# A change to a kernel

A Trainium2 kernel in Tile for eight cores. Each change is traced through the code before it is run; then its result is given, and at the end why.

## The inputs

From the reference program:

~~~python
kernel_name = 'mk_adaln_d1_jaxref_r4_9f0040'
_drawn_inputs = setup_float32
def setup_float32(seed: int=0):
    np.random.seed(seed)
    _w = jnp.asarray
    def _L0_attn_setup():
        import jax, jax.numpy as jnp
        import numpy as np
        D_INNER = 256
        STATE = 16
        DT_RANK = 64
        def _combine(carry, nxt):
            a1, b1 = carry
            a2, b2 = nxt
            return (a1 * a2, a2 * b1 + b2)
        key = jax.random.key(0)
        k_u, k_x, k_dt, k_b = jax.random.split(key, 4)
        u = jax.random.normal(k_u, (2, 512, D_INNER), dtype=jnp.float32)
        A_log = jnp.broadcast_to(jnp.log(jnp.arange(1, STATE + 1, dtype=jnp.float32))[None, :], (D_INNER, STATE))
        W_x = jax.random.normal(k_x, (DT_RANK + 2 * STATE, D_INNER), dtype=jnp.float32) * 0.02
        W_dt = jax.random.normal(k_dt, (D_INNER, DT_RANK), dtype=jnp.float32) * 0.02
        dt_init = jnp.exp(jax.random.uniform(k_b, (D_INNER,), dtype=jnp.float32) * (np.log(0.1) - np.log(0.001)) + np.log(0.001))
        b_dt = dt_init + jnp.log(-jnp.expm1(-dt_init))
        D_param = jnp.ones((D_INNER,), dtype=jnp.float32)
        return {'u': u, 'A_log': A_log, 'W_x': W_x, 'W_dt': W_dt, 'b_dt': b_dt, 'D_param': D_param}
    _L0_attn_in = _L0_attn_setup()
    def _L0_ffn_setup():
        import jax, jax.numpy as jnp
        import numpy as np
        TOP_K = 2
        key = jax.random.key(0)
        k1, k2, k3 = jax.random.split(key, 3)
        B, S, H, E = (4, 512, 256, 8)
        hidden_states = jax.random.normal(k1, (B, S, H), dtype=jnp.float32)
        Wg = jax.random.normal(k2, (H, E), dtype=jnp.float32) * H ** (-0.5)
        We = jax.random.normal(k3, (E, H, H), dtype=jnp.float32) * H ** (-0.5)
        be = jnp.zeros((E, H), dtype=jnp.float32)
        return {'hidden_states': hidden_states, 'Wg': Wg, 'We': We, 'be': be}
    _L0_ffn_in = _L0_ffn_setup()
    _L0_c = _w((lambda *s: np.random.randn(*s).astype(np.float32) * 0.05)(8, 256))
    _L0_wmod = _w((lambda *s: np.random.randn(*s).astype(np.float32) * 0.05)(256, 6 * 256) * 256 ** (-0.5))
    _d = {'L0_attn_u': _L0_attn_in['u'], 'L0_attn_A_log': _L0_attn_in['A_log'], 'L0_attn_W_x': _L0_attn_in['W_x'], 'L0_attn_W_dt': _L0_attn_in['W_dt'], 'L0_attn_b_dt': _L0_attn_in['b_dt'], 'L0_attn_D_param': _L0_attn_in['D_param'], 'L0_ffn_Wg': _L0_ffn_in['Wg'], 'L0_ffn_We': _L0_ffn_in['We'], 'L0_ffn_be': _L0_ffn_in['be'], 'L0_c': _L0_c, 'L0_wmod': _L0_wmod}
    _x0 = _d['L0_attn_u']
    _d['L0_attn_u'] = jax.random.normal(jax.random.fold_in(jax.random.key(0), 1), (8, 1024, 256), dtype=_x0.dtype)
    del _x0
    return _d
def setup_float32(seed=0):
    import zlib
    import numpy as np
    out = dict(_drawn_inputs(seed))
    spreads = {'L0_attn_D_param': (1.0, 0.2), 'L0_ffn_be': (0.0, 0.448)}
    factors = {'L0_attn_A_log': 8.0, 'L0_attn_W_x': 5.976, 'L0_attn_W_dt': 8.0, 'L0_attn_b_dt': 7.774}
    for name, (base, spread) in spreads.items():
        noise = np.random.default_rng([zlib.crc32(name.encode()), seed]).standard_normal(out[name].shape)
        drawn = base * np.exp(spread * noise) if base else spread * noise
        out[name] = jnp.asarray(drawn.astype(out[name].dtype))
    for name, factor in factors.items():
        out[name] = (out[name] * factor).astype(out[name].dtype)
    return out
def setup_inputs():
    return {k: jnp.asarray(v).astype(jnp.bfloat16) for k, v in setup_float32(0).items()}
~~~

## The kernel

This version passes the check below.

~~~python
import concourse.bass as bass
import concourse.tile as tile
from concourse import mybir
F32 = mybir.dt.float32
BF = mybir.dt.bfloat16
A = mybir.ActivationFunctionType
O = mybir.AluOpType
PSUM = bass.MemoryType.PSUM
L, D, N, E = 1024, 256, 16, 8
NB = L // 128
CH = 256
NCH = L // CH
def input_shard_spec():
    return {
        "L0_attn_u": (("core_a", "core_b", "hbm"), None, None),
        "L0_c": (("core_a", "core_b", "hbm"), None),
    }
def kernel(tc, ins, outs):
    nc = tc.nc
    out = outs[0]
    V, G, S, T = nc.vector, nc.gpsimd, nc.scalar, nc.tensor
    u_d = ins["L0_attn_u"]
    dbl_dram = nc.dram_tensor("dbl_scratch", [32, L], BF)
    with (
        tc.tile_pool(name="const", bufs=1) as cp,
        tc.tile_pool(name="work", bufs=2) as wp,
        tc.tile_pool(name="wk1", bufs=1) as w1,
        tc.tile_pool(name="small", bufs=4) as sp,
        tc.tile_pool(name="pmm", bufs=3, space=PSUM) as pmm,
        tc.tile_pool(name="pacc", bufs=2, space=PSUM) as pacc,
        tc.tile_pool(name="pex", bufs=3, space=PSUM) as pex,
    ):
        ccol = cp.tile([128, 2], BF, name="ccol")
        nc.sync.dma_start(ccol[:], ins["L0_c"][0, :].rearrange("(k p) -> p k", p=128))
        x = cp.tile([128, NB, D], BF, name="x")
        nc.sync.dma_start(x[:], u_d[0, :, :].rearrange("(c p) d -> p c d", p=128))
        wmod = cp.tile([128, 2, 6 * D], BF, name="wmod")
        nc.scalar.dma_start(wmod[:], ins["L0_wmod"][:, :].rearrange("(k p) m -> p k m", p=128))
        wx = cp.tile([96, D], BF, name="wx")
        nc.sync.dma_start(wx[:], ins["L0_attn_W_x"][:, :])
        wdt = cp.tile([128, 2, 64], BF, name="wdt")
        nc.sync.dma_start(wdt[:], ins["L0_attn_W_dt"][:, :].rearrange("(k p) r -> p k r", p=128))
        bdt = cp.tile([128, 2], BF, name="bdt")
        nc.sync.dma_start(bdt[:], ins["L0_attn_b_dt"][:].rearrange("(k p) -> p k", p=128))
        dpar = cp.tile([128, 2], BF, name="dpar")
        nc.sync.dma_start(dpar[:], ins["L0_attn_D_param"][:].rearrange("(k p) -> p k", p=128))
        alog = cp.tile([128, 2, N], BF, name="alog")
        nc.sync.dma_start(alog[:], ins["L0_attn_A_log"][:, :].rearrange("(k p) n -> p k n", p=128))
        wg = cp.tile([128, 2, E], BF, name="wg")
        nc.scalar.dma_start(wg[:], ins["L0_ffn_Wg"][:, :].rearrange("(k p) e -> p k e", p=128))
        we = cp.tile([128, 2, E, D], BF, name="we")
        for k in range(2):
            nc.scalar.dma_start(
                we[:, k], ins["L0_ffn_We"][:, k * 128:(k + 1) * 128, :].rearrange("e p m -> p e m"))
        be = cp.tile([1, E, D], BF, name="be")
        nc.scalar.dma_start(be[:], ins["L0_ffn_be"][:, :].rearrange("(o e) m -> o e m", o=1))
        ones = cp.tile([128, 128], BF, name="ones")
        G.memset(ones[:], 1.0)
        ident = cp.tile([128, 128], BF, name="ident")
        G.affine_select(ident[:], ones[:], pattern=[[-1, 128]], compare_op=O.is_equal, fill=0.0,
                        base=0, channel_multiplier=1)
        eps = cp.tile([128, 1], F32, name="eps")
        V.memset(eps[:], 1e-5)
        sig = cp.tile([128, 2], F32, name="sig")
        S.activation(sig[:], ccol[:], A.Exp, scale=-1.0)
        V.tensor_scalar(sig[:], sig[:], 1.0, None, op0=O.add)
        V.reciprocal(sig[:], sig[:])
        sil = cp.tile([128, 2], F32, name="sil")
        V.tensor_tensor(sil[:], sig[:], ccol[:], op=O.mult)
        shl = cp.tile([128, 2, 2], BF, name="shl")
        V.tensor_copy(shl[:, :, 0], sil[:])
        V.tensor_tensor(shl[:, :, 1], sil[:], shl[:, :, 0], op=O.subtract)
        pm = pmm.tile([128, 10, 2], F32, name="pm", tag="pmm")
        for j in range(10):
            for k in range(2):
                T.matmul(pm[:, j, :], lhsT=wmod[:, k, j * 128:(j + 1) * 128], rhs=shl[:, k, :],
                         start=(k == 0), stop=(k == 1))
        mod2 = cp.tile([128, 10, 2], F32, name="mod2")
        V.tensor_copy(mod2[:], pm[:])
        mod = cp.tile([128, 5, 2], F32, name="mod")
        V.tensor_tensor(mod[:].rearrange("p a b -> p (a b)"), mod2[:, :, 0], mod2[:, :, 1], op=O.add)
        sa, sb = mod[:, 0], mod[:, 3]
        ca1 = cp.tile([128, 2], F32, name="ca1")
        V.tensor_scalar(ca1[:], mod[:, 1], 1.0, None, op0=O.add)
        cb1 = cp.tile([128, 2], F32, name="cb1")
        V.tensor_scalar(cb1[:], mod[:, 4], 1.0, None, op0=O.add)
        def clamp(dst, src, shape, nm):
            sg = cp.tile(shape, F32, name="sg" + nm)
            V.tensor_scalar(sg[:], src, 0.0, 2.0, op0=O.is_ge, op1=O.mult)
            V.tensor_scalar(sg[:], sg[:], -1.0, None, op0=O.add)
            ab = cp.tile(shape, F32, name="ab" + nm)
            V.tensor_tensor(ab[:], sg[:], src, op=O.mult)
            V.tensor_scalar(ab[:], ab[:], 0.25, None, op0=O.max)
            V.tensor_tensor(dst, ab[:], sg[:], op=O.mult)
        ga = cp.tile([128, 2], F32, name="ga")
        clamp(ga[:], mod[:, 2], [128, 2], "a")
        gaD = cp.tile([128, 2], F32, name="gaD")
        V.tensor_tensor(gaD[:], ga[:], dpar[:], op=O.mult)
        srep = cp.tile([128, 2, 2, 128], BF, name="srep")
        for k in range(2):
            for i in range(2):
                V.tensor_scalar(srep[:, k, i, :], ones[:], shl[:, k, i:i + 1], None, op0=O.mult)
        pg = pmm.tile([128, D], F32, name="pg", tag="pmm")
        for q in range(4):
            T.matmul(pg[:], lhsT=srep[:, q // 2, q % 2, :], rhs=wmod[:, q // 2, 5 * D:6 * D],
                     start=(q == 0), stop=(q == 3))
        gbm = cp.tile([128, D], F32, name="gbm")
        V.tensor_copy(gbm[:], pg[:])
        gb = cp.tile([128, D], F32, name="gb")
        clamp(gb[:], gbm[:], [128, D], "b")
        dga = cp.tile([128, 2, 128], BF, name="dga")
        dgD = cp.tile([128, 2, 128], BF, name="dgD")
        for k in range(2):
            V.tensor_scalar(dga[:, k], ident[:], ga[:, k:k + 1], None, op0=O.mult)
            V.tensor_scalar(dgD[:, k], ident[:], gaD[:, k:k + 1], None, op0=O.mult)
        weg = cp.tile([128, 2, E, D], BF, name="weg")
        for k in range(2):
            G.tensor_tensor(weg[:, k], we[:, k], gb[:, None, :].to_broadcast([128, E, D]), op=O.mult)
        sbb = cp.tile([128, 2], BF, name="sbb")
        V.tensor_copy(sbb[:], sb)
        beg = cp.tile([1, E, D], BF, name="beg")
        G.tensor_tensor(beg[:], be[:], gb[0:1, None, :].to_broadcast([1, E, D]), op=O.mult)
        brow = cp.tile([1, E, D], BF, name="brow")
        for g in range(4):
            pb = pex.tile([128, 2, D], F32, name="pb", tag="pex")
            for k in range(2):
                T.matmul(pb[0:1], lhsT=sbb[:, k:k + 1], rhs=weg[:, k, 2 * g:2 * g + 2, :],
                         start=(k == 0), stop=False)
            T.matmul(pb[0:1], lhsT=ones[0:1, 0:1], rhs=beg[0:1, 2 * g:2 * g + 2, :], start=False, stop=True)
            S.activation(brow[0:1, 2 * g:2 * g + 2, :], pb[0:1], A.Copy)
        plb = pmm.tile([1, E], F32, name="plb", tag="pmm")
        for k in range(2):
            T.matmul(plb[:], lhsT=sbb[:, k:k + 1], rhs=wg[:, k, :], start=(k == 0), stop=(k == 1))
        lbrow = cp.tile([1, E], BF, name="lbrow")
        V.tensor_copy(lbrow[:], plb[:])
        wes = cp.tile([128, 2, E, D], BF, name="wes")
        wgs = cp.tile([128, 2, E], BF, name="wgs")
        for k in range(2):
            G.tensor_scalar(wes[:, k].rearrange("p e m -> p (e m)"), weg[:, k].rearrange("p e m -> p (e m)"),
                            cb1[:, k:k + 1], 1.0, op0=O.mult, op1=O.mult)
            G.tensor_scalar(wgs[:, k], wg[:, k], cb1[:, k:k + 1], 1.0, op0=O.mult, op1=O.mult)
        An = cp.tile([128, 2, N], F32, name="An")
        S.activation(An[:], alog[:], A.Exp)
        V.tensor_scalar(An[:], An[:], -1.0, None, op0=O.mult)
        bdtf = cp.tile([128, 2], F32, name="bdtf")
        V.tensor_copy(bdtf[:], bdt[:])
        wxT = cp.tile([128, 2, 96], BF, name="wxT")
        wdtT = cp.tile([64, 2, 128], BF, name="wdtT")
        for k in range(2):
            pt = pmm.tile([128, 128], BF, name="ptw", tag="pmm")
            T.transpose(pt[:, :96], wx[:, k * 128:(k + 1) * 128], ident[:96, :96])
            V.tensor_copy(wxT[:, k], pt[:, :96])
            pt2 = pmm.tile([128, 128], BF, name="ptw2", tag="pmm")
            T.transpose(pt2[:64, :], wdt[:, k], ident[:])
            V.tensor_copy(wdtT[:, k], pt2[:64, :])
        mv = cp.tile([128, NB, 2], F32, name="mv")
        for c in range(NB):
            st = sp.tile([128, 6], F32, name="st")
            V.bn_stats(st[:], x[:, c])
            V.bn_aggr(mv[:, c], st[:])
        rs = cp.tile([128, NB], F32, name="rs")
        S.activation(rs[:], mv[:, :, 1], A.Ln, bias=eps[:])
        S.activation(rs[:], rs[:], A.Exp, scale=-0.5)
        xh = cp.tile([128, NB, D], BF, name="xh")
        uT = cp.tile([128, 2, L], BF, name="uT")
        for c in range(NB):
            V.tensor_scalar(xh[:, c], x[:, c], mv[:, c, 0:1], rs[:, c:c + 1], op0=O.subtract, op1=O.mult)
        for k in range(2):
            for g in range(2):
                pt = pmm.tile([128, 512], BF, name="pxt", tag="pmm")
                for c in range(4):
                    T.transpose(pt[:, c * 128:(c + 1) * 128], xh[:, g * 4 + c, k * 128:(k + 1) * 128], ident[:])
                S.activation(uT[:, k, g * 512:(g + 1) * 512], pt[:], A.Identity, scale=ca1[:, k:k + 1],
                             bias=sa[:, k:k + 1])
        dblT = cp.tile([96, L], BF, name="dblT")
        dt = cp.tile([128, 2, L], F32, name="dt")
        dtu = cp.tile([128, 2, L], BF, name="dtu")
        for g in range(2):
            pd = pmm.tile([96, 512], F32, name="pd", tag="pmm")
            sl = slice(g * 512, (g + 1) * 512)
            for k in range(2):
                T.matmul(pd[:], lhsT=wxT[:, k], rhs=uT[:, k, sl], start=(k == 0), stop=(k == 1))
            V.tensor_copy(dblT[:, sl], pd[:])
            nc.sync.dma_start(dbl_dram[:, sl], dblT[64:96, sl])
        for g in range(2):
            sl = slice(g * 512, (g + 1) * 512)
            for k in range(2):
                pt = pmm.tile([128, 512], F32, name="pdt", tag="pmm")
                T.matmul(pt[:], lhsT=wdtT[:, k], rhs=dblT[0:64, sl], start=True, stop=True)
                S.activation(dt[:, k, sl], pt[:], A.Softplus, bias=bdtf[:, k:k + 1])
                V.tensor_tensor(dtu[:, k, sl], dt[:, k, sl], uT[:, k, sl], op=O.mult)
        osb = cp.tile([128, NB, D], BF, name="osb")
        hprev = [None, None]
        for j in range(NCH):
            tsl = slice(j * CH, (j + 1) * CH)
            brep = wp.tile([128, N, CH], BF, name="brep")
            crep = w1.tile([128, N, CH], BF, name="crep")
            nc.sync.dma_start(brep[:], dbl_dram[0:16, tsl].unsqueeze(0).to_broadcast([128, N, CH]))
            nc.sync.dma_start(crep[:], dbl_dram[16:32, tsl].unsqueeze(0).to_broadcast([128, N, CH]))
            chs = []
            for k in range(2):
                a = wp.tile([128, N, CH], F32, name="a", tag="a")
                for n in range(N):
                    S.activation(a[:, n], dt[:, k, tsl], A.Exp, scale=An[:, k, n:n + 1])
                b = wp.tile([128, N, CH], BF, name="b", tag="b")
                V.tensor_tensor(b[:], brep[:], dtu[:, k, None, tsl].to_broadcast([128, N, CH]), op=O.mult)
                h = wp.tile([128, N, CH], BF, name="h", tag=f"h{k}")
                ch = h
                for n in range(N):
                    init = 0.0 if j == 0 else hprev[k][:, n:n + 1]
                    V.tensor_tensor_scan(out=h[:, n], data0=a[:, n], data1=b[:, n], initial=init,
                                         op0=O.mult, op1=O.add)
                hl = sp.tile([128, N], F32, name="hl", tag=f"hl{k}")
                V.tensor_copy(hl[:], h[:, :, CH - 1])
                for q in range(4):
                    G.tensor_tensor(ch[:, q * 4:q * 4 + 4], h[:, q * 4:q * 4 + 4], crep[:, q * 4:q * 4 + 4], op=O.mult)
                hprev[k] = hl
                chs.append(ch)
            for s in range(CH // 128):
                c = j * (CH // 128) + s
                lsl = slice(c * 128, (c + 1) * 128)
                acc = pacc.tile([128, D], F32, name="acc", tag="acc")
                T.matmul(acc[:], lhsT=ident[:], rhs=x[:, c], start=True, stop=False, skip_group_check=True)
                for k in range(2):
                    ksl = slice(k * 128, (k + 1) * 128)
                    T.matmul(acc[:, ksl], lhsT=uT[:, k, lsl], rhs=dgD[:, k], start=False, stop=False,
                             skip_group_check=True)
                    for n in range(N):
                        T.matmul(acc[:, ksl], lhsT=chs[k][:, n, s * 128:(s + 1) * 128], rhs=dga[:, k],
                                 start=False, stop=(n == N - 1), skip_group_check=True)
                st = sp.tile([128, 6], F32, name="st2")
                V.bn_stats(st[:], acc[:])
                mv2 = sp.tile([128, 2], F32, name="mv2")
                V.bn_aggr(mv2[:], st[:])
                r2 = sp.tile([128, 1], F32, name="r2")
                S.activation(r2[:], mv2[:, 1:2], A.Ln, bias=eps[:])
                S.activation(r2[:], r2[:], A.Exp, scale=-0.5)
                nm = sp.tile([128, 1], F32, name="nm")
                V.tensor_scalar(nm[:], mv2[:, 0:1], r2[:], -1.0, op0=O.mult, op1=O.mult)
                xh2 = wp.tile([128, D], BF, name="xh2")
                S.activation(xh2[:], acc[:], A.Identity, scale=r2[:], bias=nm[:])
                pt = pmm.tile([128, 2, 128], BF, name="pt2", tag="pmm")
                for k in range(2):
                    T.transpose(pt[:, k], xh2[:, k * 128:(k + 1) * 128], ident[:])
                xT = wp.tile([128, 2, 128], BF, name="xT")
                V.tensor_copy(xT[:], pt[:])
                pl = pmm.tile([128, E], F32, name="pl", tag="pmm")
                for k in range(2):
                    T.matmul(pl[:], lhsT=xT[:, k], rhs=wgs[:, k], start=(k == 0), stop=False)
                T.matmul(pl[:], lhsT=ones[0:1, :], rhs=lbrow[:], start=False, stop=True)
                top = sp.tile([128, 8], F32, name="top")
                lg = sp.tile([128, 8], F32, name="lg")
                V.tensor_copy(lg[:], pl[:])
                V.max(top[:], lg[:])
                el = sp.tile([128, 8], F32, name="el")
                V.tensor_scalar(el[:], lg[:], top[:, 0:1], None, op0=O.subtract)
                S.activation(el[:], el[:], A.Exp)
                gm = sp.tile([128, 8], F32, name="gm")
                gs = sp.tile([128, 1], F32, name="gs")
                V.scalar_tensor_tensor(gm[:], lg[:], top[:, 1:2], el[:], op0=O.is_ge, op1=O.mult, accum_out=gs[:])
                V.reciprocal(gs[:], gs[:])
                V.tensor_scalar(gm[:], gm[:], gs[:], None, op0=O.mult)
                ge = wp.tile([128, E, D], BF, name="ge")
                for g in range(4):
                    px = pex.tile([128, 2, D], F32, name="px", tag="pex")
                    T.matmul(px[:], lhsT=ones[0:1, :], rhs=brow[0:1, 2 * g:2 * g + 2, :], start=True, stop=False)
                    for k in range(2):
                        T.matmul(px[:], lhsT=xT[:, k], rhs=wes[:, k, 2 * g:2 * g + 2, :], start=False, stop=(k == 1))
                    for i in range(2):
                        e = 2 * g + i
                        S.activation(ge[:, e], px[:, i], A.Copy, scale=gm[:, e:e + 1])
                for e in range(E):
                    T.matmul(acc[:], lhsT=ident[:], rhs=ge[:, e], start=False, stop=(e == E - 1),
                             skip_group_check=True)
                V.tensor_copy(osb[:, c], acc[:])
        src = nc.dram_tensor("gsrc", [L * D], BF)
        dst = nc.dram_tensor("gdst", [8 * L * D], BF)
        nc.sync.dma_start(src[:].rearrange("(c p d) -> p c d", p=128, d=D), osb[:])
        with tc.collective(replica_groups=[list(range(8))], shared_outs=[dst[:]], sems=1) as cc:
            (recv,) = cc.sems
            inc = cc.remote_dma_broadcast_einops(dst[:], src[:], remote_sem=recv, repeat="R c -> S (R c)")
            cc.wait_inc(recv, inc, acquire=[dst[:]])
        for r in range(8):
            eng = nc.sync if r % 2 == 0 else nc.scalar
            eng.dma_start(out[r, :, :].rearrange("(a l) d -> a (l d)", a=16),
                          dst[r * L * D:(r + 1) * L * D].rearrange("(a f) -> a f", a=16))
~~~

## The check

Each version is built for the chip and then run in the instruction-level simulator with its race detector on. The run must end, and the outputs must be finite and agree with the reference within bounds. A version can fail by a data race, a semaphore race, a deadlock, NaN or inf, wrong values, a read of memory that it has not written, or a refusal by the build. The simulator fills memory that was never written with NaN and refuses most reads of bytes that still belong to an earlier tile. Tile gives a tile its slot at its first write; tiles of one tag take their slots in the order in which the code first writes them, while other ready work may be reordered; a deadlock over slots is found when the kernel is built. The race detector takes semaphore waits and drains, with what follows from them, as order. Queue order serves between TensorE's matmuls and transposes, except in the row-tile case below; on another engine it does not order a compute instruction's write after an earlier compute instruction's read, whatever the distance. It also counts as data races, when nothing orders them, two engines on one PSUM bank and 32-partition quadrant, reads included; two matmuls from different row tiles of one tiling mode into one bank and quadrant; and two Pool instructions in which different Q7 cores both read or both write the same 16 partitions, the cores being counted from each operand's start partition. A wait on an engine's compute instruction covers its earlier compute instructions. Most reads of SBUF or PSUM bytes last written under another tensor's name are refused, padding included.

## Change 1, to the kernel above

~~~diff
--- before.py
+++ after.py
@@ -8,8 +8,9 @@
 PSUM = bass.MemoryType.PSUM
 L, D, N, E = 1024, 256, 16, 8
 NB = L // 128
-CH = 256
-NCH = L // CH
+CHUNKS = [(0, 128), (128, 256), (384, 256), (640, 256), (896, 128)]
+GROUPS = [(0, 2), (2, 6), (6, 8)]
+MAXCH = 256
 def input_shard_spec():
     return {
         "L0_attn_u": (("core_a", "core_b", "hbm"), None, None),
@@ -20,47 +21,59 @@
     out = outs[0]
     V, G, S, T = nc.vector, nc.gpsimd, nc.scalar, nc.tensor
     u_d = ins["L0_attn_u"]
-    dbl_dram = nc.dram_tensor("dbl_scratch", [32, L], BF)
+    c_dram = nc.dram_tensor("c_scratch", [16, L], BF)
+    dst = [nc.dram_tensor(f"gdst{c}", [8 * 128, D], BF) for c in range(NB)]
     with (
         tc.tile_pool(name="const", bufs=1) as cp,
+        tc.tile_pool(name="apool", bufs=8) as ap_,
+        tc.tile_pool(name="hpool", bufs=2) as hp,
+        tc.tile_pool(name="chpool", bufs=6) as chp,
         tc.tile_pool(name="work", bufs=2) as wp,
-        tc.tile_pool(name="wk1", bufs=1) as w1,
         tc.tile_pool(name="small", bufs=4) as sp,
-        tc.tile_pool(name="pmm", bufs=3, space=PSUM) as pmm,
+        tc.tile_pool(name="pmm", bufs=1, space=PSUM) as pmm,
+        tc.tile_pool(name="pb", bufs=3, space=PSUM) as pbp,
         tc.tile_pool(name="pacc", bufs=2, space=PSUM) as pacc,
-        tc.tile_pool(name="pex", bufs=3, space=PSUM) as pex,
+        tc.tile_pool(name="pxg", bufs=1, space=PSUM) as pxg,
     ):
         ccol = cp.tile([128, 2], BF, name="ccol")
         nc.sync.dma_start(ccol[:], ins["L0_c"][0, :].rearrange("(k p) -> p k", p=128))
         x = cp.tile([128, NB, D], BF, name="x")
-        nc.sync.dma_start(x[:], u_d[0, :, :].rearrange("(c p) d -> p c d", p=128))
+        xv = u_d[0, :, :].rearrange("(c p) d -> p c d", p=128)
         wmod = cp.tile([128, 2, 6 * D], BF, name="wmod")
-        nc.scalar.dma_start(wmod[:], ins["L0_wmod"][:, :].rearrange("(k p) m -> p k m", p=128))
+        wmv = ins["L0_wmod"][:, :].rearrange("(k p) m -> p k m", p=128)
+        nc.sync.dma_start(x[:, 0:2], xv[:, 0:2])
+        nc.gpsimd.dma_start(wmod[:, :, 0:512], wmv[:, :, 0:512])
+        nc.sync.dma_start(x[:, 2:NB], xv[:, 2:NB])
         wx = cp.tile([96, D], BF, name="wx")
-        nc.sync.dma_start(wx[:], ins["L0_attn_W_x"][:, :])
+        nc.gpsimd.dma_start(wx[:], ins["L0_attn_W_x"][:, :])
         wdt = cp.tile([128, 2, 64], BF, name="wdt")
         nc.sync.dma_start(wdt[:], ins["L0_attn_W_dt"][:, :].rearrange("(k p) r -> p k r", p=128))
         bdt = cp.tile([128, 2], BF, name="bdt")
         nc.sync.dma_start(bdt[:], ins["L0_attn_b_dt"][:].rearrange("(k p) -> p k", p=128))
+        alog = cp.tile([128, 2, N], BF, name="alog")
+        nc.sync.dma_start(alog[:], ins["L0_attn_A_log"][:, :].rearrange("(k p) n -> p k n", p=128))
         dpar = cp.tile([128, 2], BF, name="dpar")
         nc.sync.dma_start(dpar[:], ins["L0_attn_D_param"][:].rearrange("(k p) -> p k", p=128))
-        alog = cp.tile([128, 2, N], BF, name="alog")
-        nc.sync.dma_start(alog[:], ins["L0_attn_A_log"][:, :].rearrange("(k p) n -> p k n", p=128))
+        nc.sync.dma_start(wmod[:, :, 512:1536], wmv[:, :, 512:1536])
         wg = cp.tile([128, 2, E], BF, name="wg")
-        nc.scalar.dma_start(wg[:], ins["L0_ffn_Wg"][:, :].rearrange("(k p) e -> p k e", p=128))
+        nc.sync.dma_start(wg[:], ins["L0_ffn_Wg"][:, :].rearrange("(k p) e -> p k e", p=128))
         we = cp.tile([128, 2, E, D], BF, name="we")
         for k in range(2):
-            nc.scalar.dma_start(
+            nc.sync.dma_start(
                 we[:, k], ins["L0_ffn_We"][:, k * 128:(k + 1) * 128, :].rearrange("e p m -> p e m"))
-        be = cp.tile([1, E, D], BF, name="be")
-        nc.scalar.dma_start(be[:], ins["L0_ffn_be"][:, :].rearrange("(o e) m -> o e m", o=1))
+        be = cp.tile([E, D], BF, name="be")
+        nc.sync.dma_start(be[:], ins["L0_ffn_be"][:, :])
         ones = cp.tile([128, 128], BF, name="ones")
-        G.memset(ones[:], 1.0)
+        V.memset(ones[:], 1.0)
         ident = cp.tile([128, 128], BF, name="ident")
         G.affine_select(ident[:], ones[:], pattern=[[-1, 128]], compare_op=O.is_equal, fill=0.0,
                         base=0, channel_multiplier=1)
-        eps = cp.tile([128, 1], F32, name="eps")
-        V.memset(eps[:], 1e-5)
+        mhalf = cp.tile([128, NB], F32, name="mhalf")
+        V.memset(mhalf[:], -0.5)
+        mask32 = cp.tile([128, 32], BF, name="mask32")
+        with nc.allow_low_precision(reason="0/1 mask"):
+            V.tensor_reduce(mask32[:], ident[:].rearrange("p (q j) -> p j q", q=4),
+                            axis=mybir.AxisListType.X, op=O.add)
         sig = cp.tile([128, 2], F32, name="sig")
         S.activation(sig[:], ccol[:], A.Exp, scale=-1.0)
         V.tensor_scalar(sig[:], sig[:], 1.0, None, op0=O.add)
@@ -70,217 +83,257 @@
         shl = cp.tile([128, 2, 2], BF, name="shl")
         V.tensor_copy(shl[:, :, 0], sil[:])
         V.tensor_tensor(shl[:, :, 1], sil[:], shl[:, :, 0], op=O.subtract)
-        pm = pmm.tile([128, 10, 2], F32, name="pm", tag="pmm")
-        for j in range(10):
-            for k in range(2):
-                T.matmul(pm[:, j, :], lhsT=wmod[:, k, j * 128:(j + 1) * 128], rhs=shl[:, k, :],
-                         start=(k == 0), stop=(k == 1))
-        mod2 = cp.tile([128, 10, 2], F32, name="mod2")
-        V.tensor_copy(mod2[:], pm[:])
         mod = cp.tile([128, 5, 2], F32, name="mod")
-        V.tensor_tensor(mod[:].rearrange("p a b -> p (a b)"), mod2[:, :, 0], mod2[:, :, 1], op=O.add)
+        for (j0, j1) in ((0, 4), (4, 10)):
+            pm = pmm.tile([128, 10, 2], F32, name="pm", tag="pmm")
+            for j in range(j0, j1):
+                for k in range(2):
+                    T.matmul(pm[:, j, :], lhsT=wmod[:, k, j * 128:(j + 1) * 128], rhs=shl[:, k, :],
+                             start=(k == 0), stop=(k == 1))
+            V.tensor_reduce(mod[:].rearrange("p a b -> p (a b)")[:, j0:j1], pm[:, j0:j1],
+                            axis=mybir.AxisListType.X, op=O.add)
+            if j0 == 0:
+                ca1 = cp.tile([128, 2], F32, name="ca1")
+                V.tensor_scalar(ca1[:], mod[:, 1], 1.0, None, op0=O.add)
         sa, sb = mod[:, 0], mod[:, 3]
-        ca1 = cp.tile([128, 2], F32, name="ca1")
-        V.tensor_scalar(ca1[:], mod[:, 1], 1.0, None, op0=O.add)
         cb1 = cp.tile([128, 2], F32, name="cb1")
         V.tensor_scalar(cb1[:], mod[:, 4], 1.0, None, op0=O.add)
-        def clamp(dst, src, shape, nm):
+        An = cp.tile([128, 2, N], F32, name="An")
+        S.activation(An[:], alog[:], A.Exp)
+        G.tensor_scalar(An[:], An[:], -1.0, 1.0, op0=O.mult, op1=O.mult)
+        bdtf = cp.tile([128, 2], F32, name="bdtf")
+        G.tensor_copy(bdtf[:], bdt[:])
+        wxT = cp.tile([128, 2, 96], BF, name="wxT")
+        wdtT = cp.tile([64, 2, 128], BF, name="wdtT")
+        pt = pmm.tile([128, 2, 128], BF, name="ptw", tag="pmm")
+        for k in range(2):
+            T.transpose(pt[:, k, :96], wx[:, k * 128:(k + 1) * 128], ident[:96, :96])
+        V.tensor_copy(wxT[:, :], pt[:, :, :96])
+        pt2 = pbp.tile([128, 2, 128], BF, name="ptw2", tag="pb")
+        for k in range(2):
+            T.transpose(pt2[:64, k, :], wdt[:, k], ident[:])
+        V.tensor_copy(wdtT[:], pt2[:64])
+        mv = cp.tile([128, NB, 2], F32, name="mv")
+        vpe = cp.tile([128, NB], F32, name="vpe")
+        rs = cp.tile([128, NB], F32, name="rs")
+        nm1 = cp.tile([128, NB], F32, name="nm1")
+        xh = cp.tile([128, NB, D], BF, name="xh")
+        uT = cp.tile([128, 2, L], BF, name="uT")
+        dtrT = cp.tile([96, L], BF, name="dtrT")
+        dt = cp.tile([128, 2, L], F32, name="dt")
+        dtu = cp.tile([128, 2, L], BF, name="dtu")
+        dtuT = cp.tile([128, NB, D], BF, name="dtuT")
+        btok = cp.tile([128, NB, N], BF, name="btok")
+        bdg = cp.tile([128, NB, N, 32], BF, name="bdg")
+        for (c0, c1) in GROUPS:
+            for c in range(c0, c1):
+                st = sp.tile([128, 6], F32, name="st")
+                V.bn_stats(st[:], x[:, c])
+                V.bn_aggr(mv[:, c], st[:])
+            V.tensor_scalar(vpe[:, c0:c1], mv[:, c0:c1, 1], 1e-5, None, op0=O.add)
+            G.tensor_tensor(rs[:, c0:c1], vpe[:, c0:c1], mhalf[:, c0:c1], op=O.pow)
+            for c in range(c0, c1):
+                V.tensor_scalar(xh[:, c], x[:, c], mv[:, c, 0:1], rs[:, c:c + 1], op0=O.subtract, op1=O.mult)
+        def front(c0, c1):
+            w = (c1 - c0) * 128
+            sl = slice(c0 * 128, c1 * 128)
+            for k in range(2):
+                pt = pbp.tile([128, 512], BF, name="pxt", tag="pb")
+                for c in range(c0, c1):
+                    T.transpose(pt[:, (c - c0) * 128:(c - c0 + 1) * 128], xh[:, c, k * 128:(k + 1) * 128], ident[:])
+                S.activation(uT[:, k, sl], pt[:, :w], A.Identity, scale=ca1[:, k:k + 1], bias=sa[:, k:k + 1])
+            pd = pmm.tile([96, 512], F32, name="pd", tag="pmm")
+            for k in range(2):
+                T.matmul(pd[:, :w], lhsT=wxT[:, k], rhs=uT[:, k, sl], start=(k == 0), stop=(k == 1))
+            S.activation(dtrT[:, sl], pd[:, :w], A.Copy)
+            nc.sync.dma_start(c_dram[:, sl], dtrT[80:96, sl])
+            pbt = pbp.tile([128, 8, N], F32, name="pbt", tag="pb")
+            for c in range(c0, c1):
+                for k in range(2):
+                    T.matmul(pbt[:, c - c0], lhsT=uT[:, k, c * 128:(c + 1) * 128], rhs=wxT[:, k, 64:80],
+                             start=(k == 0), stop=(k == 1))
+            V.tensor_copy(btok[:, c0:c1], pbt[:, :c1 - c0])
+            for k in range(2):
+                pt = pbp.tile([128, 512], F32, name="pdt", tag="pb")
+                T.matmul(pt[:, :w], lhsT=wdtT[:, k], rhs=dtrT[0:64, sl], start=True, stop=True)
+                S.activation(dt[:, k, sl], pt[:, :w], A.Softplus, bias=bdtf[:, k:k + 1])
+                V.tensor_tensor(dtu[:, k, sl], dt[:, k, sl], uT[:, k, sl], op=O.mult)
+            for c in range(c0, c1):
+                pt = pmm.tile([128, 2, 128], BF, name="pdu", tag="pmm")
+                for k in range(2):
+                    T.transpose(pt[:, k], dtu[:, k, c * 128:(c + 1) * 128], ident[:])
+                V.tensor_copy(dtuT[:, c], pt[:].rearrange("p k d -> p (k d)"))
+                G.tensor_tensor(bdg[:, c], mask32[:, None, :].to_broadcast([128, N, 32]),
+                                btok[:, c, :, None].to_broadcast([128, N, 32]), op=O.mult)
+        for g in GROUPS:
+            front(*g)
+        def clamp(dst, src, shape, nm, eng):
             sg = cp.tile(shape, F32, name="sg" + nm)
-            V.tensor_scalar(sg[:], src, 0.0, 2.0, op0=O.is_ge, op1=O.mult)
-            V.tensor_scalar(sg[:], sg[:], -1.0, None, op0=O.add)
+            eng.tensor_scalar(sg[:], src, 0.0, 2.0, op0=O.is_ge, op1=O.mult)
+            eng.tensor_scalar(sg[:], sg[:], -1.0, 0.0, op0=O.add, op1=O.add)
             ab = cp.tile(shape, F32, name="ab" + nm)
-            V.tensor_tensor(ab[:], sg[:], src, op=O.mult)
-            V.tensor_scalar(ab[:], ab[:], 0.25, None, op0=O.max)
-            V.tensor_tensor(dst, ab[:], sg[:], op=O.mult)
+            eng.tensor_tensor(ab[:], sg[:], src, op=O.mult)
+            eng.tensor_scalar(ab[:], ab[:], 0.25, 1.0, op0=O.max, op1=O.mult)
+            eng.tensor_tensor(dst, ab[:], sg[:], op=O.mult)
         ga = cp.tile([128, 2], F32, name="ga")
-        clamp(ga[:], mod[:, 2], [128, 2], "a")
+        clamp(ga[:], mod[:, 2], [128, 2], "a", G)
         gaD = cp.tile([128, 2], F32, name="gaD")
-        V.tensor_tensor(gaD[:], ga[:], dpar[:], op=O.mult)
+        G.tensor_tensor(gaD[:], ga[:], dpar[:], op=O.mult)
         srep = cp.tile([128, 2, 2, 128], BF, name="srep")
         for k in range(2):
             for i in range(2):
-                V.tensor_scalar(srep[:, k, i, :], ones[:], shl[:, k, i:i + 1], None, op0=O.mult)
+                G.tensor_scalar(srep[:, k, i, :], ones[:], shl[:, k, i:i + 1], 1.0, op0=O.mult, op1=O.mult)
         pg = pmm.tile([128, D], F32, name="pg", tag="pmm")
         for q in range(4):
             T.matmul(pg[:], lhsT=srep[:, q // 2, q % 2, :], rhs=wmod[:, q // 2, 5 * D:6 * D],
                      start=(q == 0), stop=(q == 3))
         gbm = cp.tile([128, D], F32, name="gbm")
-        V.tensor_copy(gbm[:], pg[:])
+        S.activation(gbm[:], pg[:], A.Copy)
         gb = cp.tile([128, D], F32, name="gb")
-        clamp(gb[:], gbm[:], [128, D], "b")
+        clamp(gb[:], gbm[:], [128, D], "b", G)
         dga = cp.tile([128, 2, 128], BF, name="dga")
         dgD = cp.tile([128, 2, 128], BF, name="dgD")
         for k in range(2):
-            V.tensor_scalar(dga[:, k], ident[:], ga[:, k:k + 1], None, op0=O.mult)
-            V.tensor_scalar(dgD[:, k], ident[:], gaD[:, k:k + 1], None, op0=O.mult)
-        weg = cp.tile([128, 2, E, D], BF, name="weg")
-        for k in range(2):
-            G.tensor_tensor(weg[:, k], we[:, k], gb[:, None, :].to_broadcast([128, E, D]), op=O.mult)
-        sbb = cp.tile([128, 2], BF, name="sbb")
-        V.tensor_copy(sbb[:], sb)
-        beg = cp.tile([1, E, D], BF, name="beg")
-        G.tensor_tensor(beg[:], be[:], gb[0:1, None, :].to_broadcast([1, E, D]), op=O.mult)
-        brow = cp.tile([1, E, D], BF, name="brow")
-        for g in range(4):
-            pb = pex.tile([128, 2, D], F32, name="pb", tag="pex")
-            for k in range(2):
-                T.matmul(pb[0:1], lhsT=sbb[:, k:k + 1], rhs=weg[:, k, 2 * g:2 * g + 2, :],
-                         start=(k == 0), stop=False)
-            T.matmul(pb[0:1], lhsT=ones[0:1, 0:1], rhs=beg[0:1, 2 * g:2 * g + 2, :], start=False, stop=True)
-            S.activation(brow[0:1, 2 * g:2 * g + 2, :], pb[0:1], A.Copy)
+            G.tensor_scalar(dga[:, k], ident[:], ga[:, k:k + 1], 1.0, op0=O.mult, op1=O.mult)
+            G.tensor_scalar(dgD[:, k], ident[:], gaD[:, k:k + 1], 1.0, op0=O.mult, op1=O.mult)
+        for k in range(2):
+            for i in range(4):
+                G.tensor_tensor(we[:, k, 2 * i:2 * i + 2], we[:, k, 2 * i:2 * i + 2],
+                                gb[:, None, :].to_broadcast([128, 2, D]), op=O.mult)
+        sbz = cp.tile([128, 2, E, E], BF, name="sbz")
+        G.memset(sbz[:], 0.0)
+        for e in range(E):
+            G.tensor_copy(sbz[:, :, e, e], sb)
+        beg = cp.tile([E, D], BF, name="beg")
+        G.tensor_tensor(beg[:], be[:], gb[0:E, :], op=O.mult)
+        pb8 = pmm.tile([E, D], F32, name="pb8", tag="pmm")
+        T.matmul(pb8[:], lhsT=ident[0:E, 0:E], rhs=beg[:], start=True, stop=False)
+        for e in range(E):
+            for k in range(2):
+                T.matmul(pb8[:], lhsT=sbz[:, k, e], rhs=we[:, k, e, :], start=False, stop=(e == E - 1 and k == 1))
+        bes = cp.tile([E, D], BF, name="bes")
+        S.activation(bes[:], pb8[:], A.Copy)
         plb = pmm.tile([1, E], F32, name="plb", tag="pmm")
         for k in range(2):
-            T.matmul(plb[:], lhsT=sbb[:, k:k + 1], rhs=wg[:, k, :], start=(k == 0), stop=(k == 1))
+            T.matmul(plb[:], lhsT=sbz[:, k, 0, 0:1], rhs=wg[:, k, :], start=(k == 0), stop=(k == 1))
         lbrow = cp.tile([1, E], BF, name="lbrow")
-        V.tensor_copy(lbrow[:], plb[:])
+        S.activation(lbrow[:], plb[:], A.Copy)
         wes = cp.tile([128, 2, E, D], BF, name="wes")
         wgs = cp.tile([128, 2, E], BF, name="wgs")
         for k in range(2):
-            G.tensor_scalar(wes[:, k].rearrange("p e m -> p (e m)"), weg[:, k].rearrange("p e m -> p (e m)"),
-                            cb1[:, k:k + 1], 1.0, op0=O.mult, op1=O.mult)
             G.tensor_scalar(wgs[:, k], wg[:, k], cb1[:, k:k + 1], 1.0, op0=O.mult, op1=O.mult)
-        An = cp.tile([128, 2, N], F32, name="An")
-        S.activation(An[:], alog[:], A.Exp)
-        V.tensor_scalar(An[:], An[:], -1.0, None, op0=O.mult)
-        bdtf = cp.tile([128, 2], F32, name="bdtf")
-        V.tensor_copy(bdtf[:], bdt[:])
-        wxT = cp.tile([128, 2, 96], BF, name="wxT")
-        wdtT = cp.tile([64, 2, 128], BF, name="wdtT")
-        for k in range(2):
-            pt = pmm.tile([128, 128], BF, name="ptw", tag="pmm")
-            T.transpose(pt[:, :96], wx[:, k * 128:(k + 1) * 128], ident[:96, :96])
-            V.tensor_copy(wxT[:, k], pt[:, :96])
-            pt2 = pmm.tile([128, 128], BF, name="ptw2", tag="pmm")
-            T.transpose(pt2[:64, :], wdt[:, k], ident[:])
-            V.tensor_copy(wdtT[:, k], pt2[:64, :])
-        mv = cp.tile([128, NB, 2], F32, name="mv")
-        for c in range(NB):
-            st = sp.tile([128, 6], F32, name="st")
-            V.bn_stats(st[:], x[:, c])
-            V.bn_aggr(mv[:, c], st[:])
-        rs = cp.tile([128, NB], F32, name="rs")
-        S.activation(rs[:], mv[:, :, 1], A.Ln, bias=eps[:])
-        S.activation(rs[:], rs[:], A.Exp, scale=-0.5)
-        xh = cp.tile([128, NB, D], BF, name="xh")
-        uT = cp.tile([128, 2, L], BF, name="uT")
-        for c in range(NB):
-            V.tensor_scalar(xh[:, c], x[:, c], mv[:, c, 0:1], rs[:, c:c + 1], op0=O.subtract, op1=O.mult)
-        for k in range(2):
-            for g in range(2):
-                pt = pmm.tile([128, 512], BF, name="pxt", tag="pmm")
-                for c in range(4):
-                    T.transpose(pt[:, c * 128:(c + 1) * 128], xh[:, g * 4 + c, k * 128:(k + 1) * 128], ident[:])
-                S.activation(uT[:, k, g * 512:(g + 1) * 512], pt[:], A.Identity, scale=ca1[:, k:k + 1],
-                             bias=sa[:, k:k + 1])
-        dblT = cp.tile([96, L], BF, name="dblT")
-        dt = cp.tile([128, 2, L], F32, name="dt")
-        dtu = cp.tile([128, 2, L], BF, name="dtu")
-        for g in range(2):
-            pd = pmm.tile([96, 512], F32, name="pd", tag="pmm")
-            sl = slice(g * 512, (g + 1) * 512)
-            for k in range(2):
-                T.matmul(pd[:], lhsT=wxT[:, k], rhs=uT[:, k, sl], start=(k == 0), stop=(k == 1))
-            V.tensor_copy(dblT[:, sl], pd[:])
-            nc.sync.dma_start(dbl_dram[:, sl], dblT[64:96, sl])
-        for g in range(2):
-            sl = slice(g * 512, (g + 1) * 512)
-            for k in range(2):
-                pt = pmm.tile([128, 512], F32, name="pdt", tag="pmm")
-                T.matmul(pt[:], lhsT=wdtT[:, k], rhs=dblT[0:64, sl], start=True, stop=True)
-                S.activation(dt[:, k, sl], pt[:], A.Softplus, bias=bdtf[:, k:k + 1])
-                V.tensor_tensor(dtu[:, k, sl], dt[:, k, sl], uT[:, k, sl], op=O.mult)
+            for i in range(2):
+                G.tensor_scalar(wes[:, k, 4 * i:4 * i + 4], we[:, k, 4 * i:4 * i + 4],
+                                cb1[:, k:k + 1], 1.0, op0=O.mult, op1=O.mult)
         osb = cp.tile([128, NB, D], BF, name="osb")
         hprev = [None, None]
-        for j in range(NCH):
-            tsl = slice(j * CH, (j + 1) * CH)
-            brep = wp.tile([128, N, CH], BF, name="brep")
-            crep = w1.tile([128, N, CH], BF, name="crep")
-            nc.sync.dma_start(brep[:], dbl_dram[0:16, tsl].unsqueeze(0).to_broadcast([128, N, CH]))
-            nc.sync.dma_start(crep[:], dbl_dram[16:32, tsl].unsqueeze(0).to_broadcast([128, N, CH]))
-            chs = []
-            for k in range(2):
-                a = wp.tile([128, N, CH], F32, name="a", tag="a")
-                for n in range(N):
-                    S.activation(a[:, n], dt[:, k, tsl], A.Exp, scale=An[:, k, n:n + 1])
-                b = wp.tile([128, N, CH], BF, name="b", tag="b")
-                V.tensor_tensor(b[:], brep[:], dtu[:, k, None, tsl].to_broadcast([128, N, CH]), op=O.mult)
-                h = wp.tile([128, N, CH], BF, name="h", tag=f"h{k}")
-                ch = h
-                for n in range(N):
-                    init = 0.0 if j == 0 else hprev[k][:, n:n + 1]
-                    V.tensor_tensor_scan(out=h[:, n], data0=a[:, n], data1=b[:, n], initial=init,
-                                         op0=O.mult, op1=O.add)
-                hl = sp.tile([128, N], F32, name="hl", tag=f"hl{k}")
-                V.tensor_copy(hl[:], h[:, :, CH - 1])
-                for q in range(4):
-                    G.tensor_tensor(ch[:, q * 4:q * 4 + 4], h[:, q * 4:q * 4 + 4], crep[:, q * 4:q * 4 + 4], op=O.mult)
-                hprev[k] = hl
-                chs.append(ch)
-            for s in range(CH // 128):
-                c = j * (CH // 128) + s
-                lsl = slice(c * 128, (c + 1) * 128)
+        def ffn(c, acc):
+            st = sp.tile([128, 6], F32, name="st2")
+            V.bn_stats(st[:], acc[:])
+            mv2 = sp.tile([128, 2], F32, name="mv2")
+            V.bn_aggr(mv2[:], st[:])
+            v2 = sp.tile([128, 1], F32, name="v2")
+            G.tensor_scalar(v2[:], mv2[:, 1:2], 1e-5, 1.0, op0=O.add, op1=O.mult)
+            r2 = sp.tile([128, 1], F32, name="r2")
+            G.tensor_tensor(r2[:], v2[:], mhalf[:, 0:1], op=O.pow)
+            nm = sp.tile([128, 1], F32, name="nm")
+            G.tensor_scalar(nm[:], mv2[:, 0:1], r2[:], -1.0, op0=O.mult, op1=O.mult)
+            xh2 = wp.tile([128, D], BF, name="xh2")
+            S.activation(xh2[:], acc[:], A.Identity, scale=r2[:], bias=nm[:])
+            pt = pmm.tile([128, 2, 128], BF, name="pt2", tag="pmm")
+            for k in range(2):
+                T.transpose(pt[:, k], xh2[:, k * 128:(k + 1) * 128], ident[:])
+            xT = wp.tile([128, 2, 128], BF, name="xT")
+            S.activation(xT[:], pt[:], A.Copy)
+            pl = pmm.tile([128, E], F32, name="pl", tag="pmm")
+            for k in range(2):
+                T.matmul(pl[:], lhsT=xT[:, k], rhs=wgs[:, k], start=(k == 0), stop=False)
+            T.matmul(pl[:], lhsT=ones[0:1, :], rhs=lbrow[:], start=False, stop=True)
+            lg = sp.tile([128, 8], F32, name="lg")
+            V.tensor_copy(lg[:], pl[:])
+            top = sp.tile([128, 8], F32, name="top")
+            V.max(top[:], lg[:])
+            el = sp.tile([128, 8], F32, name="el")
+            V.tensor_scalar(el[:], lg[:], top[:, 0:1], None, op0=O.subtract)
+            S.activation(el[:], el[:], A.Exp)
+            gm = sp.tile([128, 8], F32, name="gm")
+            gs = sp.tile([128, 1], F32, name="gs")
+            V.scalar_tensor_tensor(gm[:], lg[:], top[:, 1:2], el[:], op0=O.is_ge, op1=O.mult, accum_out=gs[:])
+            V.reciprocal(gs[:], gs[:])
+            gmb = sp.tile([128, 8], BF, name="gmb")
+            V.tensor_scalar(gmb[:], gm[:], gs[:], None, op0=O.mult)
+            gd = wp.tile([128, E, 32], BF, name="gd")
+            G.tensor_tensor(gd[:], mask32[:, None, :].to_broadcast([128, E, 32]),
+                            gmb[:, :, None].to_broadcast([128, E, 32]), op=O.mult)
+            pgt = pmm.tile([E, 128], BF, name="pgt", tag="pmm")
+            T.transpose(pgt[:], gmb[:], ident[:])
+            gT = wp.tile([E, 128], BF, name="gT")
+            S.activation(gT[:], pgt[:], A.Copy)
+            T.matmul(acc[:], lhsT=gT[:], rhs=bes[:], start=False, stop=False, skip_group_check=True)
+            xg = wp.tile([128, 2, 4, E, 32], BF, name="xg")
+            for k in range(2):
+                px = pxg.tile([128, 4, E, 32], F32, name="px", tag="pxg")
+                for q in (0, 2, 1, 3):
+                    ps = slice(32 * q, 32 * q + 32)
+                    T.matmul(px[:, q], lhsT=xh2[ps, k * 128:(k + 1) * 128], rhs=gd[ps], start=True, stop=True,
+                             skip_group_check=True)
+                S.activation(xg[:, k], px[:], A.Copy)
+            for k in range(2):
+                for e in range(E):
+                    T.matmul(acc[:], lhsT=xg[:, k, :, e, :], rhs=wes[:, k, e, :], start=False,
+                             stop=(k == 1 and e == E - 1), skip_group_check=True)
+            S.activation(osb[:, c], acc[:], A.Copy)
+            with tc.collective(replica_groups=[list(range(8))], shared_outs=[dst[c][:, :]], sems=1) as cc:
+                (recv,) = cc.sems
+                inc = cc.remote_dma_broadcast_einops(dst[c][:, :], osb[:, c], remote_sem=recv,
+                                                     repeat="R p f -> S (R p) f")
+                cc.wait_inc(recv, inc, acquire=[dst[c][:, :]])
+            nc.sync.dma_start(out[:, c * 128:(c + 1) * 128, :],
+                              dst[c][:, :].rearrange("(r p) d -> r p d", r=8))
+        for (t0, ch) in CHUNKS:
+            tsl = slice(t0, t0 + ch)
+            crep_ = wp.tile([128, N * MAXCH], BF, name="crep")
+            crep = crep_[:, :N * ch].rearrange("p (n l) -> p n l", n=N)
+            nc.sync.dma_start(crep, c_dram[:, tsl].unsqueeze(0).to_broadcast([128, N, ch]))
+            accs = []
+            for s in range(ch // 128):
                 acc = pacc.tile([128, D], F32, name="acc", tag="acc")
-                T.matmul(acc[:], lhsT=ident[:], rhs=x[:, c], start=True, stop=False, skip_group_check=True)
+                accs.append(acc)
+                T.matmul(acc[:], lhsT=ident[:], rhs=x[:, t0 // 128 + s], start=True, stop=False, skip_group_check=True)
                 for k in range(2):
-                    ksl = slice(k * 128, (k + 1) * 128)
-                    T.matmul(acc[:, ksl], lhsT=uT[:, k, lsl], rhs=dgD[:, k], start=False, stop=False,
-                             skip_group_check=True)
-                    for n in range(N):
-                        T.matmul(acc[:, ksl], lhsT=chs[k][:, n, s * 128:(s + 1) * 128], rhs=dga[:, k],
-                                 start=False, stop=(n == N - 1), skip_group_check=True)
-                st = sp.tile([128, 6], F32, name="st2")
-                V.bn_stats(st[:], acc[:])
-                mv2 = sp.tile([128, 2], F32, name="mv2")
-                V.bn_aggr(mv2[:], st[:])
-                r2 = sp.tile([128, 1], F32, name="r2")
-                S.activation(r2[:], mv2[:, 1:2], A.Ln, bias=eps[:])
-                S.activation(r2[:], r2[:], A.Exp, scale=-0.5)
-                nm = sp.tile([128, 1], F32, name="nm")
-                V.tensor_scalar(nm[:], mv2[:, 0:1], r2[:], -1.0, op0=O.mult, op1=O.mult)
-                xh2 = wp.tile([128, D], BF, name="xh2")
-                S.activation(xh2[:], acc[:], A.Identity, scale=r2[:], bias=nm[:])
-                pt = pmm.tile([128, 2, 128], BF, name="pt2", tag="pmm")
-                for k in range(2):
-                    T.transpose(pt[:, k], xh2[:, k * 128:(k + 1) * 128], ident[:])
-                xT = wp.tile([128, 2, 128], BF, name="xT")
-                V.tensor_copy(xT[:], pt[:])
-                pl = pmm.tile([128, E], F32, name="pl", tag="pmm")
-                for k in range(2):
-                    T.matmul(pl[:], lhsT=xT[:, k], rhs=wgs[:, k], start=(k == 0), stop=False)
-                T.matmul(pl[:], lhsT=ones[0:1, :], rhs=lbrow[:], start=False, stop=True)
-                top = sp.tile([128, 8], F32, name="top")
-                lg = sp.tile([128, 8], F32, name="lg")
-                V.tensor_copy(lg[:], pl[:])
-                V.max(top[:], lg[:])
-                el = sp.tile([128, 8], F32, name="el")
-                V.tensor_scalar(el[:], lg[:], top[:, 0:1], None, op0=O.subtract)
-                S.activation(el[:], el[:], A.Exp)
-                gm = sp.tile([128, 8], F32, name="gm")
-                gs = sp.tile([128, 1], F32, name="gs")
-                V.scalar_tensor_tensor(gm[:], lg[:], top[:, 1:2], el[:], op0=O.is_ge, op1=O.mult, accum_out=gs[:])
-                V.reciprocal(gs[:], gs[:])
-                V.tensor_scalar(gm[:], gm[:], gs[:], None, op0=O.mult)
-                ge = wp.tile([128, E, D], BF, name="ge")
+                    T.matmul(acc[:, k * 128:(k + 1) * 128], lhsT=uT[:, k, t0 + s * 128:t0 + (s + 1) * 128],
+                             rhs=dgD[:, k], start=False, stop=False, skip_group_check=True)
+            npb = 512 // ch
+            for k in range(2):
+                h_ = hp.tile([128, N * MAXCH], BF, name="h", tag=f"h{k}")
+                h = h_[:, :N * ch].rearrange("p (n l) -> p n l", n=N)
                 for g in range(4):
-                    px = pex.tile([128, 2, D], F32, name="px", tag="pex")
-                    T.matmul(px[:], lhsT=ones[0:1, :], rhs=brow[0:1, 2 * g:2 * g + 2, :], start=True, stop=False)
-                    for k in range(2):
-                        T.matmul(px[:], lhsT=xT[:, k], rhs=wes[:, k, 2 * g:2 * g + 2, :], start=False, stop=(k == 1))
-                    for i in range(2):
-                        e = 2 * g + i
-                        S.activation(ge[:, e], px[:, i], A.Copy, scale=gm[:, e:e + 1])
-                for e in range(E):
-                    T.matmul(acc[:], lhsT=ident[:], rhs=ge[:, e], start=False, stop=(e == E - 1),
-                             skip_group_check=True)
-                V.tensor_copy(osb[:, c], acc[:])
-        src = nc.dram_tensor("gsrc", [L * D], BF)
-        dst = nc.dram_tensor("gdst", [8 * L * D], BF)
-        nc.sync.dma_start(src[:].rearrange("(c p d) -> p c d", p=128, d=D), osb[:])
-        with tc.collective(replica_groups=[list(range(8))], shared_outs=[dst[:]], sems=1) as cc:
-            (recv,) = cc.sems
-            inc = cc.remote_dma_broadcast_einops(dst[:], src[:], remote_sem=recv, repeat="R c -> S (R c)")
-            cc.wait_inc(recv, inc, acquire=[dst[:]])
-        for r in range(8):
-            eng = nc.sync if r % 2 == 0 else nc.scalar
-            eng.dma_start(out[r, :, :].rearrange("(a l) d -> a (l d)", a=16),
-                          dst[r * L * D:(r + 1) * L * D].rearrange("(a f) -> a f", a=16))
+                    a_ = ap_.tile([128, 4 * MAXCH], F32, name="a", tag="a")
+                    a = a_[:, :4 * ch].rearrange("p (n l) -> p n l", n=4)
+                    for i in range(4):
+                        S.activation(a[:, i], dt[:, k, tsl], A.Exp, scale=An[:, k, 4 * g + i:4 * g + i + 1])
+                    for b in range(4 // npb):
+                        pb = pbp.tile([128, npb, ch], F32, name="pb", tag="pb")
+                        n0 = 4 * g + b * npb
+                        for s in range(ch // 128):
+                            c = t0 // 128 + s
+                            for q in range(4):
+                                ps = slice(32 * q, 32 * q + 32)
+                                T.matmul(pb[:, :, s * 128 + 32 * q:s * 128 + 32 * q + 32],
+                                         lhsT=dtuT[ps, c, k * 128:(k + 1) * 128], rhs=bdg[ps, c, n0:n0 + npb, :],
+                                         start=True, stop=True, skip_group_check=True)
+                        for i in range(npb):
+                            n = n0 + i
+                            init = 0.0 if hprev[k] is None else hprev[k][:, n, -1:]
+                            V.tensor_tensor_scan(out=h[:, n], data0=a[:, b * npb + i], data1=pb[:, i], initial=init,
+                                                 op0=O.mult, op1=O.add)
+                    cht_ = chp.tile([128, 4 * MAXCH], BF, name="cht", tag="cht")
+                    cht = cht_[:, :4 * ch].rearrange("p (n l) -> p n l", n=4)
+                    G.tensor_tensor(cht, h[:, 4 * g:4 * g + 4], crep[:, 4 * g:4 * g + 4], op=O.mult)
+                    for s in range(ch // 128):
+                        for i in range(4):
+                            T.matmul(accs[s][:, k * 128:(k + 1) * 128], lhsT=cht[:, i, s * 128:(s + 1) * 128],
+                                     rhs=dga[:, k], start=False, stop=(g == 3 and i == 3), skip_group_check=True)
+                hprev[k] = h
+            for s in range(ch // 128):
+                ffn(t0 // 128 + s, accs[s])
~~~

### Trace

1. Hunks in order.
 - Constants: `CHUNKS` (128, 256, 256, 256, 128), `GROUPS`, `MAXCH`.
 - DRAM and pools: `c_scratch` [16, L], eight `gdst{c}`; SBUF pools `apool` 8, `hpool` 2, `chpool` 6; PSUM `pmm` 1, `pb` 3, `pacc` 2, `pxg` 1.
 - Loads: `x` and `wmod` split, some moved to the gpsimd queue; `be` becomes [E, D].
 - `mhalf` and `mask32` replace `eps`.
 - `mod` comes from two `pm` tiles through `tensor_reduce`.
 - `front` per group: `uT`, `dtrT`, `btok`, `dt`, `dtu`, `dtuT`, `bdg`.
 - `clamp` moves to Pool; `we` is scaled in place; `sbz`, `bes`, `wes`.
 - `ffn`: `gd`, `xg`, `px`, and one collective per token block.
 - Chunk loop: `pb` is formed by 32-row matmuls, scanned from PSUM, multiplied into `cht`, and accumulated in `accs`.

2. PSUM space. `pmm` has one bank, since its largest tile is [96, 512] F32 = 2048 B. `pb` has three tiles of 2048 B. `pacc` has two padded banks. `px` is 4·8·32·4 = 4096 B, two banks. The sum is 1+3+2+2 = 8 banks, and 8 exist. It fits exactly.

3. SBUF space. The constants come to about 75 KB (`dt`, `we`, `wes`, `bdg` at 8192 B each are the largest). `a` is 8·4096 = 32768 B, `h` 4·8192 = 32768 B, `cht` 6·2048 = 12288 B, and `work` about 28 KB. The total is near 181 KB against about 208 KiB usable. That is not close to the limit.

4. Split loads. `pm` for j 0..3 reads columns 0..511 of `wmod`, written by the gpsimd DMA. j 4..9 reads 512..1279 and `pg` reads 1280..1535, both written by the sync DMA `wmod[:, :, 512:1536]`. `x[:, 0:2]` and `x[:, 2:NB]` cover all eight blocks. Every byte read has a writer under its own name.

5. `pm` reduction. Trip one writes `pm[:, 0:4]` and reads only 0:4; trip two writes and reads 4:10. The reduction over the last axis adds the hi and lo products, as the old addition did. `mod` 0..1 come from j 0..3 and 2..4 from j 4..9, so `ca1` reads `mod[:, 1]` after its write. This closes.

6. Is B kept at the right rows? W_x rows are 0..63 for dt, 64..79 for B and 80..95 for C. `pbt` uses `wxT[:, k, 64:80]`, and the C store takes `dtrT[80:96]`. Both are correct. `c_dram` columns 0..255, 256..767 and 768..1023 are all stored by `front` before the chunks read them.

7. The diagonal arithmetic. `mask32[p, j]` sums `ident[p, q*32+j]` over q, so it is 1 where p mod 32 = j. `bdg[p, c, n, j]` is that mask times `btok[p, c, n]`. A matmul over the 32 rows of `ps` gives `dtu[d, t]·B[t, n]` at j = t mod 32. The output goes to `s*128 + 32*q`, so the values are right. The scan's `init` reads `hprev[k][:, n, -1:]`, the last column of the previous chunk's view, and `[:, :N*ch]` makes that view the right length.

8. Is the PSUM operand of the scan legal? `data0` is SBUF `a` and only `data1` is PSUM `pb`. The Trainium skill's PSUM page allows one tensor input from PSUM to VectorE, so the operand mix is within that rule.

9. Now the banks behind `pb`. The lines are `pb = pbp.tile([128, npb, ch], F32, name="pb", tag="pb")` with `npb = 512 // ch`. For the first chunk ch = 128 and npb = 4, giving 4·128·4 = 2048 B. For a middle chunk ch = 256 and npb = 2, again 2048 B. The last chunk is like the first. Each `pb` is one whole bank.

10. First trip: t0 = 0, k = 0, g = 0, b = 0, s = 0.
 - q = 0: `lhsT=dtuT[0:32, 0, 0:128]`, `rhs=bdg[0:32, 0, 0:4, :]`, output columns 0..31 of each n row, all 128 partitions.
 - q = 1: operands on partitions 32:64, output columns 32..63, same bank, same 128 partitions.
 - q = 2 and q = 3: partitions 64:96 and 96:128, same bank again.
 K is 32 and M is 128, so the four instructions sit on row tiles 0, 32, 64 and 96 of one tiling mode and write all four quadrants of one bank.

11. Does anything order q = 0 before q = 1? They are consecutive TensorE instructions on one queue, and queue order is stated not to serve across row tiles. Their inputs are already ready, and no other engine's instruction lies between them, so no wait separates them. The Trainium skill's PSUM page says that two TensorE writes from different row tiles of one tiling mode into one bank and quadrant raise a collision. Disjoint columns do not help, because the rule goes by bank and quadrant. Tile's same-bank tracking gives two TensorE instructions queue order only, with row tiles named as the exception. The pair is a PSUM race on the first trip, and it recurs for every `pb`.

12. A middle trip, t0 = 128, has s = 0 and 1 with q = 0..3 each: eight matmuls into one bank, with neighbours again on different row tiles. The fault does not depend on ch.

13. `px` in `ffn`. Bytes per q are 8·32·4 = 1024, so q = 0, 1 fill the first bank and q = 2, 3 the second. The order `(0, 2, 1, 3)` makes neighbours alternate banks. Still, q = 0 and q = 1 share a bank from row tiles 0 and 32, with only q = 2 between them and no wait. This is a second instance of the same hazard.

14. Other short-K matmuls. `pdt` has K = 64 at row 0 only; `pb8` has one K = 8 matmul, then K = 128; `pl` has two K = 128 matmuls, then K = 1 at row 0; the `acc` bias has K = 8 at row 0 amid K = 128. None puts two row tiles of one mode into a bank.

15. Slot cycles. With `pmm` at one buffer, each tile's reader is written before the next tile's first write: `pt2`, then `pl`, then `pgt`. `acc` needs two slots and a 256 chunk takes two, both freed by the copy to `osb` in the preceding `ffn` calls. No cycle shows.

16. Pool and collectives. Pool operands all start at partition 0, including `gb[0:E, :]`, so the Q7 cores match. `pow` on Pool is used as an ALU op; the Trainium skill does not say whether it is refused. Each `dst[c]` is a separate tensor with its own `recv`, and the output DMA follows `cc.wait_inc(..., acquire=...)`. The internals of the collective are not printed.

17. Weighing. Space, shapes, values and slots close. The row-tile writes into one `pb` bank come first, on the first chunk, on every schedule; `px` repeats the hazard later. The forecast is a data race reported on PSUM between the q = 0 and q = 1 matmuls into `pb`.

Verdict before the run: it fails with a data race (chance of passing: 5 in 100).

### Result

The version was refused by the build.

~~~text
AssertionError: matmul: the stationary operand (lhsT) lowers to [[2048, 128], [256, 4], [1, 32]], which must be a [K, M] pattern with exactly one free dimension (got 3 dims including the partition dim); slice or rearrange lhsT so its free dims merge (the compiler back end: "RHS AP can only have one free dimension")
~~~

## Why change 1 failed

Another version passed the same check. Against the failing version (the hunks that bear on the fault; 6 others are left out):

~~~diff
--- before.py
+++ after.py
@@ -262,25 +257,24 @@
             V.reciprocal(gs[:], gs[:])
             gmb = sp.tile([128, 8], BF, name="gmb")
             V.tensor_scalar(gmb[:], gm[:], gs[:], None, op0=O.mult)
-            gd = wp.tile([128, E, 32], BF, name="gd")
-            G.tensor_tensor(gd[:], mask32[:, None, :].to_broadcast([128, E, 32]),
-                            gmb[:, :, None].to_broadcast([128, E, 32]), op=O.mult)
+            gd = wp.tile([128, E, 128], BF, name="gd")
+            G.affine_select(gd[:], gmb[:, :, None].to_broadcast([128, E, 128]), pattern=[[0, E], [-1, 128]],
+                            compare_op=O.is_equal, fill=0.0, base=0, channel_multiplier=1)
             pgt = pmm.tile([E, 128], BF, name="pgt", tag="pmm")
             T.transpose(pgt[:], gmb[:], ident[:])
             gT = wp.tile([E, 128], BF, name="gT")
             S.activation(gT[:], pgt[:], A.Copy)
             T.matmul(acc[:], lhsT=gT[:], rhs=bes[:], start=False, stop=False, skip_group_check=True)
-            xg = wp.tile([128, 2, 4, E, 32], BF, name="xg")
-            for k in range(2):
-                px = pxg.tile([128, 4, E, 32], F32, name="px", tag="pxg")
-                for q in (0, 2, 1, 3):
-                    ps = slice(32 * q, 32 * q + 32)
-                    T.matmul(px[:, q], lhsT=xh2[ps, k * 128:(k + 1) * 128], rhs=gd[ps], start=True, stop=True,
-                             skip_group_check=True)
+            xg = wp.tile([128, 2, E, 128], BF, name="xg")
+            for k in range(2):
+                px = pxg.tile([128, E, 128], F32, name="px", tag="pxg")
+                for i in range(2):
+                    T.matmul(px[:, 4 * i:4 * i + 4], lhsT=xh2[:, k * 128:(k + 1) * 128], rhs=gd[:, 4 * i:4 * i + 4],
+                             start=True, stop=True)
                 S.activation(xg[:, k], px[:], A.Copy)
             for k in range(2):
                 for e in range(E):
-                    T.matmul(acc[:], lhsT=xg[:, k, :, e, :], rhs=wes[:, k, e, :], start=False,
+                    T.matmul(acc[:], lhsT=xg[:, k, e, :], rhs=wes[:, k, e, :], start=False,
                              stop=(k == 1 and e == E - 1), skip_group_check=True)
             S.activation(osb[:, c], acc[:], A.Copy)
             with tc.collective(replica_groups=[list(range(8))], shared_outs=[dst[c][:, :]], sems=1) as cc:
~~~

The build stops on `T.matmul(acc[:], lhsT=xg[:, k, :, e, :], rhs=wes[:, k, e, :], ...)` in `ffn`.

The tile is `xg = wp.tile([128, 2, 4, E, 32], BF, name="xg")`. Fixing k and e leaves the q axis and the j axis. One q step is E·32 = 8·32 = 256 elements with count 4; j has step 1 and count 32. A partition row holds 2·4·8·32 = 2048 elements. That gives `[[2048, 128], [256, 4], [1, 32]]`, exactly the pattern in the message. The two free dims could merge only if the q step were 32; the e axis lies between them, so they stay apart. The rule comes from the message: the stationary operand is a [K, M] pattern with exactly one free dimension.

The repair declares `xg = wp.tile([128, 2, E, 128], BF, name="xg")`, has `px` produce the same e-major order, and reads `lhsT=xg[:, k, e, :]`: 128 adjacent elements, one free dim. This cures the refusal, since the operand is now of the required form. The full 128-row matmuls with `gd` of [128, E, 128] write `px` in that order.

On a chip. The build refuses this version, so no program exists and nothing reaches a chip.

The trace in hindsight. Step 13 computed the bytes of `px` and its banks, but no step visited the consumer `lhsT=xg[:, k, :, e, :]`. Step 14 listed matmuls by K alone, and the free dims of the stationary operand `xg` went unchecked. Step 17's claim that shapes close was therefore false. The tile shape [128, 2, 4, E, 32] was printed, and indexing e between two kept axes shows a 256-element step beside a 32-element run. The one-free-dim rule itself is stated by the message.

The race of steps 10 to 13 is not run, because the build stopped first. The check's text and the PSUM page do support it: row tiles 0, 32, 64 and 96 write one `pb` bank and all quadrants, and `px` puts two of them into each of its banks. The printed hunk removes it from `px` with full 128-partition matmuls; the passing version's lines for `pb` are not printed, but that version passed the check with the race detector on. Ranking it first was wrong, since a build refusal precedes any simulated run.

Step 15 says the copy to `osb` in preceding `ffn` calls frees both `acc` slots, which holds in code order. Step 3's SBUF total was estimated, not shown in bytes.

To carry over. When a change lays out a tile with a new axis order and then slices it as `lhsT`, write out the step and count of each kept axis and check that the free axes merge into one. Do this before weighing races, because a build refusal comes first.
